# A change to a kernel

A Trainium2 kernel in raw Bass. Each change is traced through the code before it is run; then its result is given, and at the end why.

## The inputs

The reference program's inputs, by name, type and shape:

~~~text
x: float32 [2, 1024, 512]
ctx_1024: float32 [2, 2048, 512]
g_xattn: float32 [1]
g_ffn: float32 [1]
L0_xattn_cos: float32 [2048, 32]
L0_xattn_sin: float32 [2048, 32]
L0_xattn_ln_lat_g: float32 [512]
L0_xattn_ln_lat_b: float32 [512]
L0_xattn_ln_ctx_g: float32 [512]
L0_xattn_ln_ctx_b: float32 [512]
L0_xattn_Wq: float32 [512, 1024]
L0_xattn_Wkv: float32 [512, 2048]
L0_xattn_Wo: float32 [1024, 512]
L0_xattn_bo: float32 [512]
L0_ffn_rhs: float32 [512, 512]
~~~

## The kernel

This version passes the check below. Parts that the changes do not touch are left out, as marked.

~~~python
from contextlib import ExitStack
import concourse.bass as bass
from concourse import mybir
F32 = mybir.dt.float32
F32R = mybir.dt.float32r
BF16 = mybir.dt.bfloat16
ALU = mybir.AluOpType
ACT = mybir.ActivationFunctionType
AX = mybir.AxisListType
P = 128
BATCH = 2
NQ = 1024
NS = 2048
DIM = 512
HEADS = 16
DHEAD = 64
HALF = DHEAD // 2
INNER = HEADS * DHEAD
KT = DIM // P
CH = 512
CT = CH // P
# ... lines 22 to 24 left out
PAIRS = HEADS // 2
ALLPAIRS = BATCH * PAIRS
STEPS = NS // P
OT = INNER // P
SUM_ROWS = P // 4
EPS = 1e-5
# ... lines 31 to 33 left out
INT8_MAX = 127.0
ROUND = 12582912.0
# ... lines 36 to 52 left out
):
# ... lines 54 to 63 left out
    with ExitStack() as ctx:
        sb, _, sem = tools(nc, ctx)
        ident = sb("ident", [P, P])
        ident_bf = sb("ident_bf", [P, P], BF16)
# ... lines 68 to 70 left out
        gate_tanh = sb("gate_tanh", [P, 2])
# ... lines 72 to 84 left out
        def load_pair(sp, slot, b, quad, j, pair):
            for a in range(2):
                for part in range(2):
                    for half in range(2):
                        row = a * DHEAD + half * HALF
# ... lines 90 to 92 left out
            sp.dma_start(q_st[slot][:, :, :].bitcast(F32),
                         q_scr[b, bass.ds(pair * P, P), :, :]).then_inc(kqv_in[slot], 16)
# ... lines 95 to 104 left out
        late = Late(sb, sem, o_raw, o_out)
# ... lines 106 to 124 left out
        self.scale_row = sb("scale_row", [P, DIM])
# ... lines 126 to 146 left out
class PairEnds:
    def __init__(self, late, sum_scr, rec_scr, o_scr):
        self.late, self.sum_scr, self.rec_scr, self.o_scr = late, sum_scr, rec_scr, o_scr
    def store_sums(self, sp, n, half):
        late = self.late
# ... lines 152 to 154 left out
        late = self.late
# ... lines 156 to 159 left out
        late = self.late
# ... lines 161 to 164 left out
        late = self.late
# ... lines 166 to 169 left out
    def store_output(self, sp, n, half, b, pair):
        late = self.late
        cols = slice(half * CH, (half + 1) * CH)
# ... lines 173 to 175 left out
    def reciprocals(self, dve, n, half):
        late = self.late
        turn = 2 * n + half
        dve.wait_ge(late.sum_in[half], 16 * (n + 1))
        dve.tensor_tensor(late.sum_both[:, half, :, :], late.sum_sq[:, half, 0:2, :], late.sum_sq[:, half, 2:4, :],
                          ALU.add).then_inc(late.sum_joined, 1)
# ... lines 182 to 184 left out
        dve.reciprocal(late.rec_sq[:, half, :, :], late.sum_both[:, half, :, :]).then_inc(late.rec_made, 1)
    def normalise(self, eng, n, half):
        late = self.late
        cols = slice(half * CH, (half + 1) * CH)
# ... lines 189 to 195 left out
    def sb(name, shape, dt=F32):
        return ctx.enter_context(nc.sbuf_tensor(name, shape, dt))
    def ps(name, shape, dt=F32):
        return ctx.enter_context(nc.psum_tensor(name, shape, dt))
    def sem(name):
        return ctx.enter_context(nc.semaphore(name))
    return sb, ps, sem
def split_product(pe, acc, stationary, moving, waits=((), (), ())):
    terms = [(s, m) for a, b in ((0, 0), (1, 0), (0, 1))
             for s, m in zip(stationary[a], moving[b], strict=True)]
    for n, (s, m) in enumerate(terms):
# ... lines 207 to 209 left out
        last = pe.matmul(acc, s, m, start=(n == 0), stop=(n == len(terms) - 1))
    return last
def projections(nc, ctx, x, context, context_t, stat_scr, cos_t, sin_t, affines, wq, wkv, wo, rhs_t, rhs, q_scr, k_scr, v_scr,
                ident, ident_bf, ones, eps_col, g_xattn, g_ffn, gates, gate_tanh, w_stage, raw, tok, load_pair,
                v_stored, ready):
    sb, ps, sem = tools(nc, ctx)
# ... lines 216 to 218 left out
    spacer = sb("spacer", [P, 1])
    eps_sq = sb("eps_sq", [P, 1])
    warm = sb("warm", [P, 2])
    meanvar = sb("meanvar", [P, CT, 2])
    std = sb("std", [P, CT])
    rstd = sb("rstd", [P, CT])
# ... lines 225 to 257 left out
    turn_ps = ps("turn_ps", [P, KT, CH])
# ... lines 259 to 270 left out
    meanvar_made = sem("meanvar_made")
# ... lines 272 to 331 left out
    def slot_read(eng, n):
        if isinstance(n, int) and n < 2:
            return
        if isinstance(n, int) and n < QCH + 2:
# ... lines 336 to 340 left out
    def _(sp):
# ... lines 342 to 345 left out
        def load_rows(c, tok0):
            if isinstance(c, int) and c == 0:
# ... lines 348 to 350 left out
            sp.dma_start(raw[:, 0, :, :], context[bass.ds(tok0, CH), :].rearrange("(p t) d -> p t d", t=CT)
                         ).then_inc(raw_in[0], 16)
        def load_columns(c, slot, tok0):
            if isinstance(c, int) and c < 2:
# ... lines 355 to 357 left out
            sp.dma_start(ctok[slot], context_t[bass.ds(tok0, DIM), :].rearrange("(k p) c -> p k c", p=P)
                         ).then_inc(ctok_in[slot], 16)
        def spread_stats(c, slot, row):
            sp.wait_ge(ctx_rstd_made, c + 1)
            sp.dma_start(stat_scr[bass.ds(row, 2), :].rearrange("f (p t) -> p f t", t=CT), stat[:, slot, :, :]).then_inc(stat_stored, 16)
            sp.wait_ge(stat_stored, 16 * (c + 1))
            for f in range(2):
                sp.dma_start(rows[:, slot, f, :], stat_scr[bass.ds(row + f, 1), :].broadcast_to((P, CH))).then_inc(rows_in[slot], 16)
        def load_rope(c, slot, s0):
            if not isinstance(c, int) or c >= 2:
                sp.wait_ge(k_rotated, 2 * QUADS * (c - 1))
            for f, table in enumerate((cos_t, sin_t)):
                for j in range(4):
                    sp.dma_start(rope[j * HALF:(j + 1) * HALF, slot, f, :],
                                 table[:, bass.ds(s0, CH)]).then_inc(rope_in[slot], 16)
        def load_stage(w):
# ... lines 374 to 385 left out
            else:
                row = (w - 2) * P
                for k in range(2):
                    sp.dma_start(w_stage[:, s, k * INNER:(k + 1) * INNER],
                                 wkv[row:row + P, k * INNER:(k + 1) * INNER]).then_inc(stage_in[s], 16)
        def store_q(n, m):
# ... lines 392 to 394 left out
            for part, made, t in ((0, q_hi_made, q_hi), (1, q_lo_made, q_lo)):
                sp.wait_ge(made, g + 1)
                sp.dma_start(q_scr[b, m * P:(m + 1) * P, part, c0:c0 + CH],
# ... lines 398 to 402 left out
        def load_piece(i, wo_row, rhs_row):
            if isinstance(i, int) and i == 0:
# ... lines 405 to 407 left out
            sp.dma_start(wo_raw, wo[bass.ds(wo_row, P), :]).then_inc(wo_in, 16)
            sp.dma_start(rhs_raw[rhs_part, :], rhs[bass.ds(rhs_row, RHS_ROWS), :]).then_inc(rhs_in, 16)
        def store_piece(i, wo_row, rhs_row):
            sp.wait_ge(rhs_made, i + 1)
            sp.dma_start(ready.wo_scr[0, bass.ds(wo_row, P), :], wo_hi.bitcast(F32)).then_inc(ready.wo_stored, 16)
            sp.dma_start(ready.wo_scr[1, bass.ds(wo_row, P), :], wo_lo.bitcast(F32)).then_inc(ready.wo_stored, 16)
            sp.dma_start(ready.rhs_scr[bass.ds(rhs_row, RHS_ROWS), :], rhs_int[rhs_part, :]).then_inc(ready.rhs_stored, 16)
# ... lines 415 to 446 left out
        def store_v(c, t, tok0):
            sp.wait_ge(v_copied, CT * c + t + 1)
            sp.dma_start(v_scr[bass.ds(tok0 + t * P, P), :], v_out[:, t, :]).then_inc(v_stored[t], 16)
        def store_k(c, quad, b, s0, part):
            s = quad % 2
            made, t = ((k_hi_made, k_hi), (k_lo_made, k_lo))[part]
            sp.wait_ge(made, QUADS * c + quad + 1)
            for half in range(2):
                sp.dma_start(k_scr[b, quad, 2 * part + half, :, bass.ds(s0, CH)],
                             t[:, s, half, :].bitcast(F32)).then_inc(k_stored[s], 16)
        def context_chunk(c, slot, ahead, order=IN_TURN, following=True):
            row, tok2 = sp.snap(2 * c + 2), sp.snap((c + 2) * CH)
            wo_row, rhs_row = [[sp.snap((c + i) * size) for i in (1, 2)] for size in (P, RHS_ROWS)]
            b, s0, tok0 = sp.snap(c // 4), sp.snap((c % 4) * CH), sp.snap(c * CH)
            for what, j in order:
# ... lines 462 to 470 left out
                if j == 0 and following:
                    spread_stats(c + 1, 1 - slot, row)
# ... lines 473 to 494 left out
        sp.wait_ge(ready.wo_stored, 32 * OT)
# ... lines 496 to 502 left out
    def _(pool):
        pool.memset(ident[:, :], 0.0).then_inc(consts_set, 1)
        pool.memset(ident_bf[:, :], 0.0).then_inc(consts_set, 1)
# ... lines 506 to 509 left out
        for m in (ident, ident_bf):
            pool.affine_select(out=m[:, :], in_=m[:, :], compare_op=ALU.not_equal, fill=1.0, base=0,
                               pattern=[[-1, P]], channel_multiplier=1).then_inc(ident_set, 1)
        def split_wkv(w):
            pool.wait_ge(w_hi_made, w + 1)
            k = w - 2
            pool.tensor_tensor(wkv_lo[:, k, :], w_stage[:, w % WST, :], wkv_hi[:, k, :].bitcast(F32),
                               ALU.subtract).then_inc(wkv_lo_made, 1)
# ... lines 518 to 520 left out
    def _(act):
# ... lines 522 to 524 left out
        def split_weight(w):
# ... lines 526 to 528 left out
            act.activation(dst, w_stage[:, s, :], ACT.Copy).then_inc(w_hi_made, 1)
        def sqrt(n, part=CHUNK):
            tiles, _, meanvar_made, std_made, _, _ = part
            twice = isinstance(n, int) and n < QCH
            act.wait_ge(meanvar_made, turns_before(n, part) + 1)
            act.activation(std[:, tiles], meanvar[:, tiles, 1], ACT.Sqrt, bias=(eps_sq if twice else eps_col)[:, 0:1],
                           scale=1.0 + EPS if twice else 1.0).then_inc(std_made, 1)
        def affine(n):
            which = 0 if isinstance(n, int) and n < QCH else 2
            if not isinstance(n, int) or n >= 1:
                act.wait_ge(tok_lo_made, n)
            for k in range(KT):
                act.wait_ge(turned, KT * n + k + 1)
                act.activation(tok[:, k, :], turn_ps[:, k, :], ACT.Identity, bias=gains[:, which + 1, k:k + 1],
                               scale=gains[:, which, k:k + 1]).then_inc(affine_made, 1)
        def sqrt_rows(c, slot):
            act.wait_ge(ctx_aggregated, c + 1)
            act.activation(std[:, :], stat[:, slot, 1, :], ACT.Sqrt, bias=eps_col[:, 0:1]).then_inc(ctx_std_made, 1)
        def affine_columns(c, slot):
            act.wait_ge(scaled, c + 1)
            for k in range(KT):
                act.activation(ctok[slot][:, k, :], ctok[slot][:, k, :], ACT.Identity, bias=gains[:, 3, k:k + 1],
                               scale=gains[:, 2, k:k + 1]).then_inc(affine_made, 1)
# ... lines 552 to 555 left out
        def load_inverses():
            act.wait_ge(ready.scale_stored, 16)
            act.dma_start(inv_row[:, :], ready.scale_scr[1:2, :].broadcast_to((P, DIM))).then_inc(inv_row_in, 16)
# ... lines 559 to 566 left out
        def wo_high(i):
            act.wait_ge(wo_in, 16 * (i + 1))
            if not (isinstance(i, int) and i == 0):
                act.wait_ge(ready.wo_stored, 32 * i)
            act.activation(wo_hi, wo_raw, ACT.Copy).then_inc(wo_hi_made, 1)
# ... lines 572 to 578 left out
        for part in SINGLE:
            sqrt(0, part)
# ... lines 581 to 584 left out
        for n in range(QCH):
            for m in range(MT):
# ... lines 587 to 590 left out
                act.activation(q_hi[:, g % QSLOT, :], proj_ps[:, g % 4, :], ACT.Copy).then_inc(q_hi_made, 1)
# ... lines 592 to 613 left out
        def context_chunk(c, slot, ahead, order=IN_TURN):
            if ahead:
                sqrt_rows(c + 1, 1 - slot)
            for what, j in order:
                if what == "k":
                    if isinstance(c, int) and c == 0 and j == 0:
# ... lines 620 to 623 left out
                    if not (isinstance(c, int) and c == 0 and j < 2):
                        act.wait_ge(k_turning, QUADS * c + j - 1)
                    act.activation(k_raw[:, j % 2, :, :], banks(what, j, order), ACT.Copy).then_inc(k_copied, 1)
# ... lines 627 to 632 left out
                if not (isinstance(c, int) and c == 0):
                    act.wait_ge(v_stored[j], 16 * c)
                act.activation(v_out[:, j, :], banks(what, j, order), ACT.Copy).then_inc(v_copied, 1)
# ... lines 636 to 640 left out
        act.activation(gate_tanh[:, :], gates[:, :], ACT.Tanh)
# ... lines 642 to 644 left out
    def _(dve):
        def measure(n, slot, part=CHUNK):
            tiles, moments_made, meanvar_made, _, _, _ = part
            if part is CHUNK:
# ... lines 649 to 651 left out
            for t in range(CT)[tiles]:
                last = dve.bn_stats(moments[:, t, :], raw[:, slot, t, :])
            last.then_inc(moments_made, 1)
            dve.wait_ge(moments_made, turns_before(n, part) + 1)
            dve.memset(spacer[:, :], 0.0)
            for t in range(CT)[tiles]:
                last = dve.bn_aggr(meanvar[:, t, :], moments[:, t, :])
            last.then_inc(meanvar_made, 1)
        def normalise(n, slot, part=CHUNK):
            tiles, _, _, std_made, rstd_made, normed = part
            dve.wait_ge(std_made, turns_before(n, part) + 1)
            dve.reciprocal(rstd[:, tiles], std[:, tiles]).then_inc(rstd_made, 1)
            dve.wait_ge(rstd_made, turns_before(n, part) + 1)
            for t in range(CT)[tiles]:
                last = dve.tensor_scalar(raw[:, slot, t, :], raw[:, slot, t, :], meanvar[:, t, 0:1],
                                         rstd[:, t:t + 1], ALU.subtract, ALU.mult)
            last.then_inc(normed, 1)
        def measure_rows(c, slot):
            dve.wait_ge(raw_in[0], 16 * (c + QCH // 2))
            for t in range(CT):
                last = dve.bn_stats(moments[:, t, :], raw[:, 0, t, :])
            last.then_inc(ctx_moments_made, 1)
            if not (isinstance(c, int) and c < 2):
                dve.wait_ge(stat_stored, 16 * (c - 1))
            dve.wait_ge(ctx_moments_made, c + 1)
            dve.memset(spacer[:, :], 0.0)
            for t in range(CT):
                last = dve.bn_aggr(stat[:, slot, :, t], moments[:, t, :])
            last.then_inc(ctx_aggregated, 1)
        def invert_rows(c, slot):
            dve.wait_ge(ctx_std_made, c + 1)
            dve.reciprocal(stat[:, slot, 1, :], std[:, :]).then_inc(ctx_rstd_made, 1)
        def normalise_columns(c, slot):
# ... lines 685 to 687 left out
            dve.tensor_tensor(ctok[slot], ctok[slot], spread[0], ALU.subtract).then_inc(centred, 1)
            dve.wait_ge(centred, c + 1)
            dve.tensor_tensor(ctok[slot], ctok[slot], spread[1], ALU.mult).then_inc(scaled, 1)
        def rhs_column(i):
            dve.wait_ge(rhs_col_in, 16 * (i + 1))
            dve.tensor_reduce(rhs_amax[:, i:i + 1], rhs_col[:, :], AX.X, ALU.max,
                              apply_absolute_value=True).then_inc(rhs_amax_made, 1)
        def rhs_scale():
            dve.wait_ge(rhs_amax_made, KT)
            dve.tensor_scalar(rhs_scales[:, 0, :], rhs_amax[:, :], 1e-12, 1.0 / INT8_MAX, ALU.max,
                              ALU.mult).then_inc(rhs_scale_made, 1)
            dve.wait_ge(rhs_scale_made, 1)
            dve.reciprocal(rhs_scales[:, 1, :], rhs_scales[:, 0, :]).then_inc(rhs_inv_made, 1)
        def wo_low(i):
            dve.wait_ge(wo_hi_made, i + 1)
            dve.tensor_tensor(wo_lo, wo_raw, wo_hi.bitcast(F32), ALU.subtract).then_inc(wo_lo_made, 1)
        def rhs_integers(i):
            dve.wait_ge(rhs_in, 16 * (i + 1))
            if isinstance(i, int) and i == 0:
                dve.wait_ge(inv_row_in, 16)
            dve.tensor_tensor(rhs_raw[rhs_part, :], rhs_raw[rhs_part, :], inv_row[rhs_part, :], ALU.mult
                              ).then_inc(rhs_scaled, 1)
            dve.wait_ge(rhs_scaled, i + 1)
            dve.tensor_scalar(rhs_raw[rhs_part, :], rhs_raw[rhs_part, :], ROUND, ROUND + INT8_MAX, ALU.add, ALU.min
                              ).then_inc(rhs_rounded, 1)
            dve.wait_ge(rhs_rounded, i + 1)
            if not (isinstance(i, int) and i == 0):
                dve.wait_ge(ready.rhs_stored, 16 * i)
            dve.tensor_scalar(rhs_int[rhs_part, :], rhs_raw[rhs_part, :], ROUND - INT8_MAX, ROUND, ALU.max, ALU.subtract
                              ).then_inc(rhs_made, 1)
        def tok_split(n, slot, source):
            slot_read(dve, n)
            for half in range(2):
                part = slice(half * KT // 2, (half + 1) * KT // 2)
                dve.wait_ge(affine_made, KT * n + part.stop)
                last = dve.tensor_copy(tok_hi[:, slot, part, :], source[:, part, :])
            last.then_inc(tok_hi_made, 1)
            dve.wait_ge(tok_hi_made, n + 1)
            dve.tensor_tensor(tok_lo[:, slot, :, :], source[:, :, :], tok_hi[:, slot, :, :].bitcast(F32),
                              ALU.subtract).then_inc(tok_lo_made, 1)
        def wq_rest(w):
            dve.wait_ge(w_hi_made, w + 1)
            dve.tensor_tensor(wq_lo[:, w, :, :], w_stage[:, w, :].rearrange("p (t c) -> p t c", c=WQ_COLS),
                              wq_hi[:, w, :, :].bitcast(F32), ALU.subtract).then_inc(w_lo_made, 1)
        for i, part in enumerate(SINGLE):
            measure(0, 0, part)
# ... lines 734 to 740 left out
        for n in range(QCH):
            slot = (n + 1) % 2
            for m in range(MT):
                g = MT * n + m
                dve.wait_ge(q_hi_made, g + 1)
                dve.tensor_tensor(q_lo[:, g % QSLOT, :], proj_ps[:, g % 4, :],
                                  q_hi[:, g % QSLOT, :].bitcast(F32), ALU.subtract).then_inc(q_lo_made, 1)
# ... lines 748 to 768 left out
        def context_chunk(c, slot, ahead):
# ... lines 770 to 772 left out
            for j in range(QUADS):
# ... lines 774 to 776 left out
                for f, made in ((0, k_cos), (1, k_sin)):
                    last = dve.tensor_tensor(made[:, :, :], k_raw[:, s, :, :],
                                             rope[:, slot, f:f + 1, :].broadcast_to((P, 2, CH)), ALU.mult)
                last.then_inc(k_turning, 1)
                dve.wait_ge(k_turning, g + 1)
                if not (isinstance(c, int) and c == 0 and j < 2):
                    dve.wait_ge(k_lo_made, g - 1)
                dve.tensor_tensor(k_rot[:, s, 0, :], k_cos[:, 0, :], k_sin[:, 1, :], ALU.subtract).then_inc(k_rotated, 1)
                dve.tensor_tensor(k_rot[:, s, 1, :], k_cos[:, 1, :], k_sin[:, 0, :], ALU.add).then_inc(k_rotated, 1)
                dve.wait_ge(k_rotated, 2 * g + 2)
                if not (isinstance(c, int) and c == 0 and j < 2):
# ... lines 788 to 790 left out
                dve.tensor_tensor(k_lo[:, s, :, :], k_rot[:, s, :, :], k_hi[:, s, :, :].bitcast(F32),
                                  ALU.subtract).then_inc(k_lo_made, 1)
# ... lines 793 to 806 left out
    def _(pe):
        def turn(n, slot):
            pe.wait_ge(normed, n)
            for k in range(KT):
                pe.wait_ge(affine_made, KT * (n - 1) + k + 1)
                for t in range(CT):
                    last = pe.transpose(turn_ps[:, k, t * P:(t + 1) * P], raw[:, slot, t, k * P:(k + 1) * P],
                                        ident[:, :])
                last.then_inc(turned, 1)
# ... lines 816 to 818 left out
        def turn_singles():
            for t in range(CT):
                pe.wait_ge(front_normed, t + 1)
                for k in range(KT):
                    last = pe.transpose(turn_ps[:, k, t * P:(t + 1) * P], raw[:, 0, t, k * P:(k + 1) * P], ident[:, :])
                    if t == CT - 1:
                        last.then_inc(turned, 1)
# ... lines 826 to 829 left out
        for n in range(QCH):
            slot = n % 2
            for m in range(MT):
# ... lines 833 to 836 left out
                last = split_product(
# ... lines 838 to 841 left out
                last.then_inc(q_summed, 1)
# ... lines 843 to 846 left out
        def context_chunk(c, slot, ahead, order=IN_TURN):
            for what, j in order:
                if what == "k":
                    if order is K_AHEAD and j == 3:
                        pe.wait_ge(affine_made, KT * QCH)
                    elif not (isinstance(c, int) and c == 0 and j == 0):
                        pe.wait_ge(k_copied, QUADS * c + j)
                    for half in range(2):
                        if isinstance(c, int) and c == 0 and j == 0:
                            pe.wait_ge(q_lo_made, QCH * MT - 1 + half)
                        cols = (2 * j + half) * P
                        last = split_product(
                            pe, banks(what, j, order)[:, half, :],
                            [[w[:, k, cols:cols + P] for k in range(KT)] for w in (wkv_hi, wkv_lo)],
                            [[t[:, slot, k, :] for k in range(KT)] for t in (tok_hi, tok_lo)],
                            [[(tok_hi_made, c + QCH + 1)], [], [(tok_lo_made, c + QCH + 1)]])
                    last.then_inc(k_summed, 1)
                    continue
                if not (isinstance(c, int) and c == 0 and j == 0) and not (order is K_AHEAD and j == 3):
                    pe.wait_ge(v_copied, CT * c + j)
                for half in range(2):
                    cols = INNER + half * CH
                    last = split_product(
                        pe, banks(what, j, order)[:, half, :],
                        [[t[:, slot, k, j * P:(j + 1) * P] for k in range(KT)] for t in (tok_hi, tok_lo)],
                        [[w[:, k, cols:cols + CH] for k in range(KT)] for w in (wkv_hi, wkv_lo)])
                last.then_inc(v_summed, 1)
# ... lines 874 to 878 left out
def attention(nc, ctx, load_pair, k_st, q_st, v_st, kqv_in, v_stored, late, ends, gate_tanh, bo, ready,
              bo_row, o_scr, ones):
    sb, ps, sem = tools(nc, ctx)
# ... lines 882 to 884 left out
    HALF_BATCHES = BATCHES // 2
    BANKS = 3
# ... lines 887 to 904 left out
    def first(n, k=1):
        return isinstance(n, int) and n < k
# ... lines 907 to 916 left out
    def _(sp):
        def load(n, slot, b, pair):
            quad, j = sp.snap(pair // 2), sp.snap((pair % 2) * 2)
            if not first(n, 2):
                sp.wait_ge(valued, BATCHES * (n - 1))
            load_pair(sp, slot, b, quad, j, pair)
        def after(n, where, before, loading=None):
# ... lines 924 to 936 left out
        def load_prepared():
            sp.wait_ge(ready.wo_stored, 32 * OT)
            sp.wait_ge(ready.rhs_stored, 16 * OT)
            sp.wait_ge(ready.scale_stored, 16)
            sp.dma_start(bo_row[:, :], bo.broadcast_to((P, DIM))).then_inc(bo_in, 16)
            for part, tile in ((0, late.wo_hi), (1, late.wo_lo)):
                sp.dma_start(tile[:, :, :].bitcast(F32), ready.wo_scr[part].rearrange("(t p) n -> p t n", p=P)
# ... lines 944 to 946 left out
            sp.dma_start(late.scale_row[:, :], ready.scale_scr[0:1, :].broadcast_to((P, DIM))).then_inc(late.prepared_in, 16)
# ... lines 948 to 953 left out
        with sp.Fori(1, ALLPAIRS // 2 - 1) as i:
            for slot in range(2):
                n = 2 * i + slot
                here, last, ahead = [(sp.snap((n + d) // PAIRS), sp.snap((n + d) % PAIRS)) for d in (0, -1, 2)]
                after(n, here, last, (slot,) + ahead)
        n = ALLPAIRS - 2
        after(n, (BATCH - 1, PAIRS - 2), (BATCH - 1, PAIRS - 3))
        for half in range(2):
# ... lines 962 to 969 left out
    def _(pe):
        def scores(n, slot, b):
            if b == 0:
                pe.wait_ge(kqv_in[slot], KQV * (n // 2 + 1))
            for u in range(b * BATCH_UNITS, (b + 1) * BATCH_UNITS):
                half, s = divmod(u, STEPS)
                cols = slice(half * CH, (half + 1) * CH)
                if u >= BANKS:
                    pe.wait_ge(exped, UNITS * n + u - BANKS + 1)
                elif not first(n):
                    pe.wait_ge(exped, UNITS * n - (UNITS - 1 - u) % BANKS)
                for t, (k_part, q_part) in enumerate(TERMS):
                    for a in range(2):
                        rows = slice(a * DHEAD, (a + 1) * DHEAD)
                        last = pe.matmul(score_ps[:, u % BANKS, a, :], k_st[slot][rows, k_part, s * P:(s + 1) * P],
                                         q_st[slot][rows, q_part, cols], start=(t == 0), stop=(t == len(TERMS) - 1))
                last.then_inc(scored, 1)
        def values(n, slot, b):
            pe.wait_ge(clipped, BATCHES * n + b + 1)
            if b % HALF_BATCHES == 0 and not (first(n) and b == 0):
                pe.wait_ge(late.o_copied, 2 * n + b // HALF_BATCHES)
            for i in range(BATCH_UNITS):
                s = (b * BATCH_UNITS + i) % STEPS
                for a in range(2):
                    rows = slice(a * DHEAD, (a + 1) * DHEAD)
                    last = pe.matmul(value_ps[rows, :], v_st[slot][:, s, rows], prob[:, b % 2, i, a * CH:(a + 1) * CH],
                                     start=(s == 0), stop=(s == STEPS - 1))
            last.then_inc(valued, 1)
        def sums(n, half):
            pe.wait_ge(added, ADDS * (2 * n + half + 1))
            if not (first(n) and half == 0):
                pe.wait_ge(late.sum_copied, 2 * n + half)
            for j in range(2):
                for a in range(2):
                    row = (2 * j + a) * SUM_ROWS
                    last = pe.matmul(sum_ps[row:row + SUM_ROWS, :], ones[:, 0:SUM_ROWS], prob_sum[:, half, j, a, :],
                                     start=True, stop=True)
            last.then_inc(summed, 1)
        def pair(n, slot):
            for b in range(BATCHES):
# ... lines 1010 to 1012 left out
                elif not first(n):
                    values(n - 1, 1 - slot, BATCHES - 1)
                if b == 1 and not first(n):
# ... lines 1016 to 1022 left out
    def _(act):
        def exps(n, b):
            for u in range(b * BATCH_UNITS, (b + 1) * BATCH_UNITS):
                if u % BATCH_UNITS == 0 and not (first(n) and b < 2):
# ... lines 1027 to 1029 left out
                act.activation(prob[:, b % 2, u % BATCH_UNITS, :], score_ps[:, u % BANKS, :, :], ACT.Exp, scale=SCALE
                               ).then_inc(exped, 1)
        def copy_values(n, half):
            act.wait_ge(valued, BATCHES * n + HALF_BATCHES * (half + 1))
            if not first(n):
                act.wait_ge(late.o_made, 2 * n + half - 1)
            act.activation(late.o_raw[:, half * CH:(half + 1) * CH], value_ps[:, :], ACT.Copy).then_inc(late.o_copied, 1)
        def copy_sums(n, half):
            act.wait_ge(summed, 2 * n + half + 1)
            if not (first(n) and half == 0):
                act.wait_ge(late.sum_stored, 16 * (2 * n + half))
            act.activation(late.sum_row[:, :], sum_ps[:, :], ACT.Copy).then_inc(late.sum_copied, 1)
        def pair(n, slot):
            for b in range(BATCHES):
                if b == 1 and not first(n):
# ... lines 1045 to 1047 left out
                if b == 2 and not first(n):
# ... lines 1049 to 1052 left out
                if isinstance(n, int) and n == ALLPAIRS - 2 and b == 6:
                    act.wait_ge(bo_in, 16)
                    act.activation(late.bo_gated[:, :], bo_row[:, :], ACT.Copy, scale=gate_tanh[:, 0:1])
        all_pairs(act, pair)
        act.wait_ge(late.o_loaded[0], 16)
        act.activation(late.o_hi[:, 0, :, :], late.o_in[:, 0, :, :], ACT.Copy).then_inc(late.o_hi_made, 1)
# ... lines 1059 to 1061 left out
    def _(dve):
# ... lines 1063 to 1065 left out
            dve.tensor_scalar(tile, tile, CLIP_LOW, CLIP_HIGH, ALU.max, ALU.min).then_inc(clipped, 1)
        def add_probs(n, b):
            half, part = divmod(b, HALF_BATCHES)
            total = prob_sum[:, half, :, :, :].rearrange("p j a c -> p j (a c)")
            halves = [prob[:, b % 2, j:j + 2, :] for j in (0, 2)]
            before = ADDS * (2 * n + half) + 2 * part - 1
            dve.wait_ge(clipped, BATCHES * n + b + 1)
            if part == 0:
                if not first(n):
                    dve.wait_ge(summed, 2 * (n - 1) + half + 1)
                dve.tensor_tensor(total, halves[0], halves[1], ALU.add).then_inc(added, 1)
                return
            for j in range(2):
                dve.wait_ge(added, before + j)
                dve.tensor_tensor(total, total, halves[j], ALU.add).then_inc(added, 1)
        def pair(n, slot):
            for b in range(BATCHES):
                clip(n, b)
                add_probs(n, b)
                if b == 7 and not (isinstance(n, int) and n == ALLPAIRS - 1):
                    ends.reciprocals(dve, n, 0)
                if b == 1 and not first(n):
                    ends.normalise(dve, n - 1, 0)
                if b == 3 and not first(n):
                    ends.reciprocals(dve, n - 1, 1)
                if b == 5 and not first(n):
                    ends.normalise(dve, n - 1, 1)
        all_pairs(dve, pair)
def output(nc, ctx, x, o_scr, out, late, ends, gate_tanh, ident_bf, eps_col):
    sb, ps, sem = tools(nc, ctx)
    TILES = BATCH * NQ // P
    TPB = NQ // P
    DEPTH = 5
    PEELED = TPB
    LAST = ALLPAIRS - 1
    o_lo = sb("o_lo", [P, 2, OT, P], F32R)
    x_in = sb("x_in", [P, 2, DIM])
    x_bias = sb("x_bias", [P, 2, DIM])
    x_mid = sb("x_mid", [P, 4, DIM])
    y_clip = sb("y_clip", [P, DIM])
    unround = sb("unround", [P, 1])
    y_int = sb("y_int", [P, 2, DIM], BF16)
    y_qt = sb("y_qt", [P, 2, KT, P], BF16)
    moments = sb("moments3", [P, 6])
    spacer = sb("spacer3", [P, 1])
    warm = sb("warm3", [P, 1])
    meanvar = sb("meanvar3", [P, 2, 2])
    std = sb("std3", [P, 2, 1])
    rstd = sb("rstd3", [P, 1])
    amax = sb("amax", [P, 1])
    lscale = sb("lscale", [P, 1])
    linv = sb("linv", [P, 1])
    lgate = sb("lgate", [P, 4, 1])
    z = sb("z", [P, 2, DIM])
    res = sb("res", [P, 2, DIM])
    last_res = sb("last_res", [P, DIM])
    wo_ps = ps("wo_ps", [P, 2, DIM])
    turn_ps = ps("turn3_ps", [P, 2, 2 * KT, P], BF16)
    ffn_ps = ps("ffn_ps", [P, 2, DIM])
    y = ps("y", [P, DIM])
    y_round = ps("y_round", [P, DIM])
    x_loaded = [sem(f"x_loaded{i}") for i in range(2)]
    o_lo_made = sem("o_lo_made3")
    biased = sem("biased")
    attended = sem("attended")
    mid_made = sem("mid_made")
    chain = sem("chain")
    CHAIN = 8
    meanvar_made = sem("meanvar_made3")
    std_made = sem("std_made3")
    unround_set = sem("unround_set")
    int_made = sem("int_made")
    int_turned = sem("int_turned")
    qt_copied = sem("qt_copied")
    multiplied = sem("multiplied")
# ... lines 1141 to 1146 stand in the diff
        return isinstance(t, int) and t == TILES - 1
    def there(t):
        return not isinstance(t, int) or 0 <= t < TILES
    def all_turns(eng, turn):
        for t in range(PEELED):
            turn(t, [(t - k) % 2 for k in range(DEPTH + 1)])
        with eng.Fori(PEELED // 2, TILES // 2) as i:
            for j in range(2):
                turn(2 * i + j, [(j - k) % 2 for k in range(DEPTH + 1)])
        for t in range(TILES, TILES + DEPTH):
            turn(t, [(t - k) % 2 for k in range(DEPTH + 1)])
    def mid_slot(eng, t):
        return t % 4 if isinstance(t, int) else eng.snap(t % 4)
    block = ctx.enter_context(nc.Block())
    @block.sync
    def _(sp):
        def load_x(t, s, row):
            if not first(t, 2):
                sp.wait_ge(biased, t - 1)
            sp.dma_start(x_in[:, s, :], x[bass.ds(row, P), :]).then_inc(x_loaded[s], 16)
        def turn(t, slots):
            b, col, row = sp.snap(t // TPB), sp.snap((t % TPB) * P), sp.snap((t - 1) * P)
            s = slots[0]
            if there(t) and not first(t, 2):
                sp.wait_ge(o_lo_made, t - 1)
                sp.dma_start(late.o_in[:, s, :, :],
                             o_scr[b, :, bass.ds(col, P)].rearrange("(k p) n -> p k n", p=P)
                             ).then_inc(late.o_loaded[s], 16)
            if there(t - 1):
                load_x(t - 1, slots[1], row)
            if isinstance(t, int) and t == 1:
                ends.store_sums(sp, LAST, 1)
            if isinstance(t, int) and t == 2:
                ends.load_sums(sp, LAST, 1)
            if isinstance(t, int) and t in (4, 5):
                for half in range(2):
                    (ends.store_reciprocals if t == 4 else ends.load_reciprocals)(sp, LAST, half)
            if isinstance(t, int) and t == TPB - 1:
                for half in range(2):
                    ends.store_output(sp, LAST, half, BATCH - 1, PAIRS - 1)
# ... lines 1187 to 1194 stand in the diff
            terms = []
            if there(t - 1):
                s = slots[1]
                pe.wait_ge(late.o_hi_made, t)
                if not first(t - 1, 2):
                    pe.wait_ge(mid_made, t - 2)
                terms = [(o[:, s, k, :], w[:, k, :]) for o, w in
                         ((late.o_hi, late.wo_hi), (late.o_hi, late.wo_lo), (o_lo, late.wo_hi)) for k in range(OT)]
            def attend(part):
# ... lines 1204 to 1213 stand in the diff
                if not first(t - 3, 2):
                    pe.wait_ge(qt_copied, t - 4)
                for k in range(KT):
                    last = pe.transpose(turn_ps[:, s, k, :], y_int[:, s, k * P:(k + 1) * P], ident_bf[:, :])
# ... lines 1218 to 1224 stand in the diff
                    pe.wait_ge(z_made, t - 4)
                for k in range(KT):
                    last = pe.matmul(ffn_ps[:, s, :], y_qt[:, s, k, :], late.rhs_qt[:, k, :],
                                     start=(k == 0), stop=(k == KT - 1))
                last.then_inc(multiplied, 1)
        all_turns(pe, turn)
    @block.scalar
    def _(act):
        def turn(t, slots):
            if there(t) and not first(t):
                s = slots[0]
                act.wait_ge(late.o_loaded[s], 16 * (t // 2 + 1))
                if not first(t, 2):
                    act.wait_ge(attended, t - 1)
                act.activation(late.o_hi[:, s, :, :], late.o_in[:, s, :, :], ACT.Copy).then_inc(late.o_hi_made, 1)
            if there(t - 2):
# ... lines 1241 to 1271 stand in the diff
                dve.wait_ge(res_made, t - 5)
            dve.scalar_tensor_tensor(out=x_mid[:, s4, :], in0=wo_ps[:, s, :], scalar=gate_tanh[:, 0:1],
                                     in1=x_bias[:, s, :], op0=ALU.mult, op1=ALU.add).then_inc(mid_made, 1)
            dve.wait_ge(late.o_loaded[0], 16)
            dve.wait_ge(mid_made, t - 1)
            dve.bn_stats(moments[:, :], x_mid[:, s4, :]).then_inc(chain, 1)
            dve.wait_ge(chain, CHAIN * (t - 2) + 1)
            dve.memset(spacer[:, :], 0.0)
# ... lines 1280 to 1285 stand in the diff
            dve.scalar_tensor_tensor(out=z[:, s, :], in0=ffn_ps[:, s, :], scalar=lgate[:, s4, :],
                                     in1=late.scale_row[:, :], op0=ALU.mult, op1=ALU.mult).then_inc(z_made, 1)
        def quantise(t, slots):
            s, s4 = slots[2], mid_slot(dve, t - 2)
            base = CHAIN * (t - 2)
            dve.wait_ge(std_made, t - 1)
            dve.reciprocal(rstd[:, :], std[:, s, :]).then_inc(chain, 1)
            dve.wait_ge(chain, base + 2)
            dve.tensor_scalar(y[:, :], x_mid[:, s4, :], meanvar[:, s, 0:1], rstd[:, 0:1],
                              ALU.subtract, ALU.mult).then_inc(chain, 1)
            dve.wait_ge(chain, base + 3)
            dve.tensor_reduce(amax[:, :], y[:, :], AX.X, ALU.max, apply_absolute_value=True).then_inc(chain, 1)
# ... lines 1298 to 1303 stand in the diff
            dve.tensor_scalar(y_round[:, :], y[:, :], linv[:, 0:1], ROUND, ALU.mult, ALU.add).then_inc(chain, 1)
            dve.wait_ge(chain, base + 7)
            if not first(t - 2):
                dve.wait_ge(int_made, t - 2)
            dve.tensor_scalar(y_clip[:, :], y_round[:, :], ROUND + INT8_MAX, ROUND - INT8_MAX,
                              ALU.min, ALU.max).then_inc(chain, 1)
        def turn(t, slots):
            if there(t - 2):
                measure(t, slots)
# ... lines 1313 to 1325 stand in the diff
        def turn(t, slots):
            if there(t):
                s = slots[0]
                pool.wait_ge(late.o_hi_made, t + 1)
                pool.tensor_tensor(o_lo[:, s, :, :], late.o_in[:, s, :, :], late.o_hi[:, s, :, :].bitcast(F32),
                                   ALU.subtract).then_inc(o_lo_made, 1)
            if there(t - 1):
                s = slots[1]
                pool.wait_ge(x_loaded[s], 16 * ((t - 1) // 2 + 1))
# ... lines 1335 to 1351 stand in the diff
           L0_ffn_rhs):
    import numpy as np
    import concourse.bacc as bacc
    from concourse.bass_utils import run_bass_kernel_spmd
    wkv = np.asarray(L0_xattn_Wkv)
    wk = wkv[:, :INNER].reshape(DIM, QUADS, 4, 2, HALF).transpose(0, 1, 3, 2, 4).reshape(DIM, INNER)
    affines = np.stack([np.asarray(v).reshape(KT, P) for v in (
        L0_xattn_ln_lat_g, L0_xattn_ln_lat_b, L0_xattn_ln_ctx_g, L0_xattn_ln_ctx_b)]).transpose(2, 0, 1)
    arrays = {
        "x_dram": np.asarray(x).reshape(BATCH * NQ, DIM),
        "context_dram": np.asarray(ctx_1024).reshape(BATCH * NS, DIM),
        "context_t_dram": np.asarray(ctx_1024).reshape(CCH, CH, DIM).transpose(0, 2, 1).reshape(CCH * DIM, CH),
        "g_xattn_dram": np.asarray(g_xattn).reshape(1, 1),
        "g_ffn_dram": np.asarray(g_ffn).reshape(1, 1),
        "cos_dram": np.asarray(L0_xattn_cos).T,
        "sin_dram": np.asarray(L0_xattn_sin).T,
        "affines_dram": affines,
        "wq_dram": np.asarray(L0_xattn_Wq),
        "wkv_dram": np.concatenate([wk, wkv[:, INNER:]], axis=1),
        "wo_dram": np.asarray(L0_xattn_Wo),
        "bo_dram": np.asarray(L0_xattn_bo).reshape(1, DIM),
        "rhs_t_dram": np.asarray(L0_ffn_rhs).T,
        "rhs_dram": np.asarray(L0_ffn_rhs),
    }
    arrays = {name: np.ascontiguousarray(a) for name, a in arrays.items()}
    nc = bacc.Bacc("TRN2", target_bir_lowering=False, num_devices=1)
    args = [nc.dram_tensor(name, a.shape, mybir.dt.from_np(a.dtype), kind="ExternalInput").ap()
            for name, a in arrays.items()]
    result = nc.dram_tensor("out_dram", (BATCH * NQ, DIM), F32, kind="ExternalOutput").ap()
    flamingo_kernel(nc, *args, result)
    ran = run_bass_kernel_spmd(nc, [arrays], core_ids=[0])
    return ran.results[0]["out_dram"].reshape(BATCH, NQ, DIM)
~~~

## The check

Each version is built for the chip and then run in the instruction-level simulator with its race detector on. The run must end, and the outputs must be finite and agree with the reference within bounds. A version can fail by a data race, a semaphore race, a deadlock, NaN or inf, wrong values, a read of memory that it has not written, or a refusal by the build. The simulator fills memory that was never written with NaN and refuses most reads of bytes that still belong to an earlier tile.

## Change 1, to the kernel above

~~~diff
--- before.py
+++ after.py
@@ -1141,6 +1141,24 @@
     z_made = sem("z_made")
     res_made = sem("res_made")
     res_stored = [sem(f"res_stored{i}") for i in range(2)]
+    END = TILES - 1
+    ES = END % 2
+    HALVES = [slice(h * DIM // 2, (h + 1) * DIM // 2) for h in range(2)]
+    KHALVES = [range(h * KT // 2, (h + 1) * KT // 2) for h in range(2)]
+    end_moments = sb("end_moments", [P, 2, 6])
+    round_col = sb("round_col", [P, 1])
+    end_attended = sem("end_attended")
+    end_mid_made = sem("end_mid_made")
+    end_rounded = sem("end_rounded")
+    end_clipped = sem("end_clipped")
+    end_low_made = sem("end_low_made")
+    end_high_made = sem("end_high_made")
+    end_turned = sem("end_turned")
+    end_copied = sem("end_copied")
+    end_multiplied = sem("end_multiplied")
+    end_z_made = sem("end_z_made")
+    end_res_made = sem("end_res_made")
+    end_stored = sem("end_stored")
     def first(t, k=1):
         return isinstance(t, int) and t < k
     def is_last(t):
@@ -1187,8 +1205,14 @@
                 for half in range(2):
                     sp.wait_ge(late.o_stored[half], 16 * ALLPAIRS)
         all_turns(sp, turn)
+        for tile in (END - 2, END - 1):
+            sp.wait_ge(res_made, tile + 1)
+            sp.dma_start(out[tile * P:(tile + 1) * P, :], res[:, tile % 2, :]).then_inc(res_stored[tile % 2], 16)
+        sp.wait_ge(end_res_made, 1)
+        sp.dma_start(out[END * P:(END + 1) * P, HALVES[0]], last_res[:, HALVES[0]]).then_inc(end_stored, 16)
         for s in range(2):
-            sp.wait_ge(res_stored[s], 16 * TILES // 2)
+            sp.wait_ge(res_stored[s], 16 * (TILES // 2 - s))
+        sp.wait_ge(end_stored, 32)
     @block.tensor
     def _(pe):
         def turn(t, slots):
@@ -1204,10 +1228,31 @@
                 for n in part:
                     last = pe.matmul(wo_ps[:, slots[1], :], *terms[n], start=(n == 0), stop=(n == 3 * OT - 1))
                 return last
+            def attend_half(part, half):
+                for n in part:
+                    o, w = terms[n]
+                    last = pe.matmul(wo_ps[:, ES, HALVES[half]], o, w[:, HALVES[half]], start=False,
+                                     stop=(half == 1 and n == 3 * OT - 1))
+                return last
             if first(t - 1) and terms:
                 pe.wait_ge(late.prepared_in, 64)
             if terms:
                 attend(range(0, 2 * OT))
+            if is_last(t - 3):
+                for half in range(2):
+                    pe.wait_ge((end_low_made, end_high_made)[half], 1)
+                    for k in KHALVES[half]:
+                        last = pe.transpose(turn_ps[:, ES, k, :], y_int[:, ES, k * P:(k + 1) * P], ident_bf[:, :])
+                    last.then_inc(end_turned, 1)
+                pe.wait_ge(z_made, t - 4)
+                for half in range(2):
+                    for k in range(KT):
+                        if half == 0 and k % (KT // 2) == 0:
+                            pe.wait_ge(end_copied, 1 + k // (KT // 2))
+                        last = pe.matmul(ffn_ps[:, ES, HALVES[half]], y_qt[:, ES, k, :], late.rhs_qt[:, k, HALVES[half]],
+                                         start=(k == 0), stop=(k == KT - 1))
+                    last.then_inc(end_multiplied, 1)
+                return
             if there(t - 3):
                 s = slots[3]
                 pe.wait_ge(int_made, t - 2)
@@ -1218,7 +1263,11 @@
                 last.then_inc(int_turned, 1)
             if terms:
                 pe.wait_ge(o_lo_made, t)
-                attend(range(2 * OT, 3 * OT)).then_inc(attended, 1)
+                if is_last(t - 1):
+                    attend_half(range(2 * OT, 3 * OT), 0).then_inc(end_attended, 1)
+                    attend_half(range(2 * OT, 3 * OT), 1).then_inc(attended, 1)
+                else:
+                    attend(range(2 * OT, 3 * OT)).then_inc(attended, 1)
             if there(t - 3):
                 pe.wait_ge(qt_copied, t - 2)
                 if not first(t - 3, 2):
@@ -1241,31 +1290,63 @@
                 s = slots[2]
                 act.wait_ge(meanvar_made, t - 1)
                 act.activation(std[:, s, :], meanvar[:, s, 1:2], ACT.Sqrt, bias=eps_col[:, 0:1]).then_inc(std_made, 1)
-            if there(t - 3):
+            if is_last(t - 3):
+                act.wait_ge(multiplied, t - 4)
+                for half in range(2):
+                    act.wait_ge(end_turned, half + 1)
+                    part = slice(KHALVES[half].start, KHALVES[half].stop)
+                    act.activation(y_qt[:, ES, part, :], turn_ps[:, ES, part, :], ACT.Copy).then_inc(end_copied, 1)
+            elif there(t - 3):
                 s = slots[3]
                 act.wait_ge(int_turned, t - 2)
                 if not first(t - 3, 2):
                     act.wait_ge(multiplied, t - 4)
                 act.activation(y_qt[:, s, :, :], turn_ps[:, s, 0:KT, :], ACT.Copy).then_inc(qt_copied, 1)
-            if there(t - 2):
+            if is_last(t - 2):
+                act.wait_ge(chain, CHAIN * (t - 2) + 6)
+                act.activation(y_round[:, HALVES[1]], y[:, HALVES[1]], ACT.Identity, scale=linv[:, 0:1],
+                               bias=round_col[:, 0:1]).then_inc(end_rounded, 1)
+                act.wait_ge(chain, CHAIN * (t - 1))
+                act.wait_ge(int_turned, t - 3)
+                act.activation(y_int[:, ES, HALVES[0]], y_clip[:, HALVES[0]], ACT.Identity, bias=unround[:, 0:1]
+                               ).then_inc(end_low_made, 1)
+            elif there(t - 2):
                 s = slots[2]
                 act.wait_ge(chain, CHAIN * (t - 1))
                 if not first(t - 2, 2):
                     act.wait_ge(int_turned, t - 3)
                 act.activation(y_int[:, s, :], y_clip[:, :], ACT.Identity, bias=unround[:, 0:1]).then_inc(int_made, 1)
-            if there(t - 5):
+            if there(t - 5) and not (isinstance(t, int) and t - 5 >= END - 2):
                 s = slots[5]
                 row = act.snap((t - 5) * P)
                 act.wait_ge(res_made, t - 4)
-                act.dma_start(out[bass.ds(row, P), :], last_res[:, :] if is_last(t - 5) else res[:, s, :]
-                              ).then_inc(res_stored[s], 16)
-        act.wait_ge(unround_set, 1)
+                act.dma_start(out[bass.ds(row, P), :], res[:, s, :]).then_inc(res_stored[s], 16)
+            if is_last(t - 5):
+                act.wait_ge(end_res_made, 2)
+                act.dma_start(out[END * P:(END + 1) * P, HALVES[1]], last_res[:, HALVES[1]]).then_inc(end_stored, 16)
+        act.wait_ge(unround_set, 2)
         act.activation(warm[:, :], eps_col[:, :], ACT.Sqrt)
         all_turns(act, turn)
     @block.vector
     def _(dve):
         def measure(t, slots):
             s, s4 = slots[2], mid_slot(dve, t - 2)
+            if is_last(t - 2):
+                dve.wait_ge(biased, t - 1)
+                dve.wait_ge(res_made, t - 5)
+                for half, (done, made, count) in enumerate(((end_attended, end_mid_made, 1), (attended, mid_made, t - 1))):
+                    cols = HALVES[half]
+                    dve.wait_ge(done, count)
+                    dve.scalar_tensor_tensor(out=x_mid[:, s4, cols], in0=wo_ps[:, s, cols], scalar=gate_tanh[:, 0:1],
+                                             in1=x_bias[:, s, cols], op0=ALU.mult, op1=ALU.add).then_inc(made, 1)
+                    dve.wait_ge(made, count)
+                    last = dve.bn_stats(end_moments[:, half, :], x_mid[:, s4, cols])
+                last.then_inc(chain, 1)
+                dve.wait_ge(chain, CHAIN * (t - 2) + 1)
+                dve.memset(spacer[:, :], 0.0)
+                dve.bn_aggr(meanvar[:, s, :], end_moments[:, :, :].rearrange("p h m -> p (h m)")
+                            ).then_inc(meanvar_made, 1)
+                return
             dve.wait_ge(attended, t - 1)
             dve.wait_ge(biased, t - 1)
             if not first(t - 2, 4):
@@ -1280,6 +1361,17 @@
             dve.bn_aggr(meanvar[:, s, :], moments[:, :]).then_inc(meanvar_made, 1)
         def finish(t, slots):
             s, s4 = slots[4], mid_slot(dve, t - 4)
+            if is_last(t - 4):
+                dve.wait_ge(res_made, t - 5)
+                for half, cols in enumerate(HALVES):
+                    dve.wait_ge(end_multiplied, half + 1)
+                    dve.scalar_tensor_tensor(out=z[:, s, cols], in0=ffn_ps[:, s, cols], scalar=lgate[:, s4, :],
+                                             in1=late.scale_row[:, cols], op0=ALU.mult, op1=ALU.mult
+                                             ).then_inc(end_z_made, 1)
+                    dve.wait_ge(end_z_made, half + 1)
+                    dve.tensor_tensor(last_res[:, cols], z[:, s, cols], x_mid[:, s4, cols], ALU.add
+                                      ).then_inc(end_res_made, 1)
+                return
             dve.wait_ge(multiplied, t - 3)
             if not first(t - 4, 2):
                 dve.wait_ge(res_made, t - 5)
@@ -1298,6 +1390,22 @@
             dve.wait_ge(chain, base + 4)
             dve.tensor_scalar(lscale[:, :], amax[:, :], 1e-12, 1.0 / INT8_MAX, ALU.max, ALU.mult).then_inc(chain, 1)
             dve.wait_ge(chain, base + 5)
+            if is_last(t - 2):
+                dve.reciprocal(linv[:, :], lscale[:, :]).then_inc(chain, 1)
+                dve.wait_ge(chain, base + 6)
+                dve.tensor_scalar(y_round[:, HALVES[0]], y[:, HALVES[0]], linv[:, 0:1], ROUND, ALU.mult, ALU.add
+                                  ).then_inc(chain, 1)
+                dve.wait_ge(int_made, t - 2)
+                for half, (done, count, made) in enumerate(((chain, base + 7, chain), (end_rounded, 1, end_clipped))):
+                    dve.wait_ge(done, count)
+                    dve.tensor_scalar(y_clip[:, HALVES[half]], y_round[:, HALVES[half]], ROUND + INT8_MAX,
+                                      ROUND - INT8_MAX, ALU.min, ALU.max).then_inc(made, 1)
+                dve.wait_ge(end_clipped, 1)
+                dve.wait_ge(int_turned, t - 3)
+                dve.tensor_scalar(y_int[:, ES, HALVES[1]], y_clip[:, HALVES[1]], ROUND, None, ALU.subtract
+                                  ).then_inc(end_high_made, 1)
+                dve.tensor_scalar(lgate[:, s4, :], lscale[:, :], gate_tanh[:, 1:2], None, ALU.mult)
+                return
             dve.tensor_scalar(lgate[:, s4, :], lscale[:, :], gate_tanh[:, 1:2], None, ALU.mult)
             dve.reciprocal(linv[:, :], lscale[:, :]).then_inc(chain, 1)
             dve.wait_ge(chain, base + 6)
@@ -1313,13 +1421,10 @@
             if isinstance(t, int) and t == 3:
                 for half in range(2):
                     ends.reciprocals(dve, LAST, half)
-            ending = isinstance(t, int) and t == TILES + 1
-            if there(t - 4) and not ending:
+            if there(t - 4):
                 finish(t, slots)
             if there(t - 2):
                 quantise(t, slots)
-            if ending:
-                finish(t, slots)
         all_turns(dve, turn)
     @block.gpsimd
     def _(pool):
@@ -1335,17 +1440,17 @@
                 if not first(t - 1, 2):
                     pool.wait_ge(mid_made, t - 2)
                 pool.tensor_tensor(x_bias[:, s, :], x_in[:, s, :], late.bo_gated[:, :], ALU.add).then_inc(biased, 1)
-            if there(t - 4):
+            if there(t - 4) and not is_last(t - 4):
                 s, s4 = slots[4], mid_slot(pool, t - 4)
                 pool.wait_ge(z_made, t - 3)
-                if not first(t - 4, 2) and not is_last(t - 4):
+                if not first(t - 4, 2):
                     pool.wait_ge(res_stored[s], 16 * ((t - 4) // 2))
-                pool.tensor_tensor(last_res[:, :] if is_last(t - 4) else res[:, s, :], z[:, s, :], x_mid[:, s4, :],
-                                   ALU.add).then_inc(res_made, 1)
+                pool.tensor_tensor(res[:, s, :], z[:, s, :], x_mid[:, s4, :], ALU.add).then_inc(res_made, 1)
             if isinstance(t, int) and t == 5:
                 for half in range(2):
                     ends.normalise(pool, LAST, half)
         pool.memset(unround[:, :], -ROUND).then_inc(unround_set, 1)
+        pool.memset(round_col[:, :], ROUND).then_inc(unround_set, 1)
         all_turns(pool, turn)
 def kernel(x, ctx_1024, g_xattn, g_ffn, L0_xattn_cos, L0_xattn_sin, L0_xattn_ln_lat_g, L0_xattn_ln_lat_b,
            L0_xattn_ln_ctx_g, L0_xattn_ln_ctx_b, L0_xattn_Wq, L0_xattn_Wkv, L0_xattn_Wo, L0_xattn_bo,
~~~

### Trace

1. Hunks in order.
   - Names: END, ES, HALVES, KHALVES; SBUF `end_moments`, `round_col`; twelve `end_*` semaphores.
   - SP: stores tiles END-2 and END-1 from `res`, and the first half of `last_res`; new final waits.
   - PE: `attend_half` on `wo_ps`; last tile's transposes into `turn_ps` and matmuls into `ffn_ps` in halves.
   - ACT: last `y_qt` copies in halves, `y_round` high half, `y_int` low half, second half of the output store.
   - DVE: halved measure, finish and quantise for the last tile; `lgate` moved to the end; `finish` always before `quantise`.
   - Pool: no add for the last tile; memset of `round_col`.

2. Numbers. TILES = 2*1024/128 = 16, END = 15, ES = 1, DEPTH = 5. `all_turns` runs 0..7 peeled, 8..15 in the loop and 16..20 after. Tile 15 is attended at t=16, measured and quantised at 17, multiplied at 18, finished at 19, stored at 20. All of these t are ints, so `is_last` fires exactly there. HALVES = 0:256 and 256:512; KHALVES = 0,1 and 2,3.

3. Output counts. SP waits `res_made` 14 and 15 for tiles 13 and 14. ACT now skips t-5 >= 13, so it stores tiles 0..12. `res_stored[0]`: tiles 0..14 even, 8 stores, 128 = 16*(8-0). `res_stored[1]`: tiles 1..13 odd, 7 stores, 112 = 16*(8-1). Pool for tile 14 waits 16*7, given by the even tiles 0..12; for tile 13 it waits 16*6, given by 1..11. SP's own stores need that pool work first, so they cannot fill those waits early. `end_stored` has two DMAs and one wait, for 32. These close.

4. Does a wait hang? At t=17 DVE runs measure, then `finish` for tile 13, which waits `multiplied` 14 from PE at t=16. That needs `int_made` 14 from ACT at t=16's turn or earlier, hence quantise of tile 13 at t=15. There is no loop. ACT at t=17 copies tile 14's transposes before waiting for chain; PE at t=17 needs `int_made` 15, raised by ACT at t=16. At t=18 PE waits `z_made` 14, raised by DVE at t=17. No cycle among the printed waits.

5. Chain counts for tile 15, base 120: bn_stats 121, rstd 122, y 123, amax 124, lscale 125, linv 126, low `y_round` 127, low `y_clip` 128. ACT waits CHAIN*15+6 = 126 for `linv` and 128 for the clip. High `y_clip` raises `end_clipped` instead. Eight increments are kept.

6. SBUF hazards. `y_clip` overwrite waits `int_made` 15, so tile 14 was read. `y_int` slot 1 waits `int_turned` 14 on both writers. `y_qt` slot 1 waits `multiplied` 14. `x_mid` slot 3 waits `res_made` 12, tile 11. `z` slot 1 waits `res_made` 14, tile 13. `round_col` is written by pool before ACT's `unround_set` 2. `end_moments` has both halves written before chain 121. These hold. `y_int` high half written by DVE as bf16 goes to SBUF, which is legal.

7. Accumulation. At t=16, `attend(range(0, 16))` starts the bank over 512 columns; `attend_half(..., 0)` and `(..., 1)` then add terms 16..23 with `start=False`. Every column gets 24 terms. In `ffn_ps`, half 1 opens with `start=(k == 0)`, which clears bits over the whole bank but leaves the data; half 0 is already complete. Values stay right if nothing overlaps.

8. Who touches the bank of `wo_ps[:, 1, :]` after `end_attended`? `wo_ps` is [P, 2, 512] fp32, 2048 bytes a slot, so each slot is one bank and both halves share it. PE: `attend_half(range(2 * OT, 3 * OT), 0).then_inc(end_attended, 1)`, followed at once by eight matmuls into columns 256:512. DVE at t=17: `dve.wait_ge(done, count)` with `end_attended` 1, then reads `wo_ps[:, s, cols]` with s = (17-2)%2 = 1, columns 0:256. `biased` 16 and `res_made` 12 do not depend on the second PE half. Nothing orders this read against the PE writes. The Trainium skill, page "PSUM — Partial Sum Buffer", says two engines on one bank and quadrant collide even at disjoint columns, and that the chip does not arbitrate. The old form waited for `attended`, after all matmuls.

9. Same question for `ffn_ps[:, 1, :]`: `end_multiplied` 1 rises after half 0, and PE proceeds directly to the four matmuls of half 1 in the same 2 KiB bank while DVE reads half 0 for `z`. Nothing in PE's half 1 waits for `end_z_made`. The same conflict.

10. `y` and `y_round` are one bank each. After chain 126 DVE reads `y` low and writes `y_round` low, while ACT reads `y` high and writes `y_round` high, also released by 126. Both engines are in both banks with no wait between them. `turn_ps` slot 1 is also one bank (8*128*2 = 2048 bytes): ACT copies k 0,1 after `end_turned` 1, and PE writes k 2,3 once `end_high_made` is up. Another possible overlap.

11. Does `lgate` for tile 15 still have an ordered reader? The write is now the last quantise instruction, with no increment. Its reader is `finish` at t=19, on DVE, after waits on `res_made` 14 and `end_multiplied`. `end_multiplied` comes from `end_high_made`, raised before the `lgate` write, and from `z_made` 14, earlier too. So no semaphore covers this write. The skill's VectorE page says the DRAIN does not make same-engine read-after-write safe, though one intervening DVE op removed the stale read, and tile 14's `finish` intervenes at t=18. A weaker finding, of the same class.

12. Weighing: counts, slots and values hold, and the halved pipeline should end. The overlap in step 8 is met first in the last tile and follows directly from the release point; steps 9 and 10 repeat it on three more banks. The forecast is an unordered access to a PSUM bank, reported as a data race. The remaining doubt is whether the detector judges disjoint columns of a bank.

Verdict before the run: it fails with a data race (chance of passing: 17 in 100).

### Result

The version failed with a data race.

~~~text
PsumBankConflict: PSUM bank conflict (core 0): DVE READ(wo_ps) and the earlier PE WRITE(wo_ps) both use PSUM bank 1, partitions 0-31, and nothing orders them: the earlier instruction is PE instruction #6774 and engine DVE is only synchronized with PE instructions through #6766.
Prior Instruction I-7865 :  PE Matmult out=[dt.float32@wo_ps_set+768:[[1024, 128], [1, 256]]] in=[dt.float32r@wo_hi_set+3840:[[4096, 128], [1, 256]], dt.float32r@o_lo_set+1920:[[2048, 128], [1, 128]]] start_tensor_calc=False stop_tensor_calc=True tile_size=(128, 128) tile_position=(0, 0)  update:S[attended]++1
Current Instruction I-8426 : DVE TensorScalarPtr wait:S[end_attended]>=1 out=[dt.float32@x_mid_set+1536:[[2048, 128], [1, 256]]] in=[dt.float32@wo_ps_set+512:[[1024, 128], [1, 256]], dt.float32@gate_tanh_set:[[2, 128], [1, 1]], dt.float32@x_bias_set+512:[[1024, 128], [1, 256]]] op0=AluOpType.mult reverse0=False op1=AluOpType.add reverse1=False apply_transpose=False is_tensor_scalar_addr=False is_scalar_tensor_tensor=True is_tensor_tensor_scan=False negate_second_output=False  update:S[end_mid_made]++1
~~~

## Trying a fix

Step 8 found this fault: PE #6774, the last half-1 matmul in bank 1, stands past #6766, the half-0 matmul through which DVE is ordered by `end_attended`. Steps 9 and 10 name the same slip in the other banks. Concurrent halves need separate banks; step 11's `lgate` write needs a covering increment.

~~~diff
--- before.py
+++ after.py
@@ -1232,23 +1232,30 @@
                 for n in part:
                     o, w = terms[n]
-                    last = pe.matmul(wo_ps[:, ES, HALVES[half]], o, w[:, HALVES[half]], start=False,
-                                     stop=(half == 1 and n == 3 * OT - 1))
+                    last = pe.matmul(wo_ps[:, (ES + half) % 2, HALVES[half]], o, w[:, HALVES[half]], start=(n == 0),
+                                     stop=(n == 3 * OT - 1))
                 return last
             if first(t - 1) and terms:
                 pe.wait_ge(late.prepared_in, 64)
             if terms:
-                attend(range(0, 2 * OT))
+                if is_last(t - 1):
+                    for half in range(2):
+                        pe.wait_ge(mid_made, t - 2 + half)
+                        attend_half(range(0, 2 * OT), half)
+                else:
+                    attend(range(0, 2 * OT))
             if is_last(t - 3):
                 for half in range(2):
                     pe.wait_ge((end_low_made, end_high_made)[half], 1)
                     for k in KHALVES[half]:
-                        last = pe.transpose(turn_ps[:, ES, k, :], y_int[:, ES, k * P:(k + 1) * P], ident_bf[:, :])
+                        last = pe.transpose(turn_ps[:, (ES + half) % 2, k, :], y_int[:, ES, k * P:(k + 1) * P],
+                                            ident_bf[:, :])
                     last.then_inc(end_turned, 1)
-                pe.wait_ge(z_made, t - 4)
                 for half in range(2):
+                    pe.wait_ge(z_made, t - 4 + half)
                     for k in range(KT):
                         if half == 0 and k % (KT // 2) == 0:
                             pe.wait_ge(end_copied, 1 + k // (KT // 2))
-                        last = pe.matmul(ffn_ps[:, ES, HALVES[half]], y_qt[:, ES, k, :], late.rhs_qt[:, k, HALVES[half]],
+                        last = pe.matmul(ffn_ps[:, (ES + half) % 2, HALVES[half]], y_qt[:, ES, k, :],
+                                         late.rhs_qt[:, k, HALVES[half]],
                                          start=(k == 0), stop=(k == KT - 1))
                     last.then_inc(end_multiplied, 1)
@@ -1296,5 +1303,6 @@
                     act.wait_ge(end_turned, half + 1)
                     part = slice(KHALVES[half].start, KHALVES[half].stop)
-                    act.activation(y_qt[:, ES, part, :], turn_ps[:, ES, part, :], ACT.Copy).then_inc(end_copied, 1)
+                    act.activation(y_qt[:, ES, part, :], turn_ps[:, (ES + half) % 2, part, :], ACT.Copy
+                                   ).then_inc(end_copied, 1)
             elif there(t - 3):
                 s = slots[3]
@@ -1304,6 +1312,6 @@
                 act.activation(y_qt[:, s, :, :], turn_ps[:, s, 0:KT, :], ACT.Copy).then_inc(qt_copied, 1)
             if is_last(t - 2):
-                act.wait_ge(chain, CHAIN * (t - 2) + 6)
-                act.activation(y_round[:, HALVES[1]], y[:, HALVES[1]], ACT.Identity, scale=linv[:, 0:1],
+                act.wait_ge(chain, CHAIN * (t - 2) + 7)
+                act.activation(y[:, HALVES[1]], y[:, HALVES[1]], ACT.Identity, scale=linv[:, 0:1],
                                bias=round_col[:, 0:1]).then_inc(end_rounded, 1)
                 act.wait_ge(chain, CHAIN * (t - 1))
@@ -1338,5 +1346,5 @@
                     cols = HALVES[half]
                     dve.wait_ge(done, count)
-                    dve.scalar_tensor_tensor(out=x_mid[:, s4, cols], in0=wo_ps[:, s, cols], scalar=gate_tanh[:, 0:1],
+                    dve.scalar_tensor_tensor(out=x_mid[:, s4, cols], in0=wo_ps[:, (s + half) % 2, cols], scalar=gate_tanh[:, 0:1],
                                              in1=x_bias[:, s, cols], op0=ALU.mult, op1=ALU.add).then_inc(made, 1)
                     dve.wait_ge(made, count)
@@ -1366,5 +1374,5 @@
                 for half, cols in enumerate(HALVES):
                     dve.wait_ge(end_multiplied, half + 1)
-                    dve.scalar_tensor_tensor(out=z[:, s, cols], in0=ffn_ps[:, s, cols], scalar=lgate[:, s4, :],
+                    dve.scalar_tensor_tensor(out=z[:, s, cols], in0=ffn_ps[:, (s + half) % 2, cols], scalar=lgate[:, s4, :],
                                              in1=late.scale_row[:, cols], op0=ALU.mult, op1=ALU.mult
                                              ).then_inc(end_z_made, 1)
@@ -1399,11 +1407,11 @@
                 for half, (done, count, made) in enumerate(((chain, base + 7, chain), (end_rounded, 1, end_clipped))):
                     dve.wait_ge(done, count)
-                    dve.tensor_scalar(y_clip[:, HALVES[half]], y_round[:, HALVES[half]], ROUND + INT8_MAX,
+                    dve.tensor_scalar(y_clip[:, HALVES[half]], (y_round, y)[half][:, HALVES[half]], ROUND + INT8_MAX,
                                       ROUND - INT8_MAX, ALU.min, ALU.max).then_inc(made, 1)
+                dve.tensor_scalar(lgate[:, s4, :], lscale[:, :], gate_tanh[:, 1:2], None, ALU.mult)
                 dve.wait_ge(end_clipped, 1)
                 dve.wait_ge(int_turned, t - 3)
                 dve.tensor_scalar(y_int[:, ES, HALVES[1]], y_clip[:, HALVES[1]], ROUND, None, ALU.subtract
                                   ).then_inc(end_high_made, 1)
-                dve.tensor_scalar(lgate[:, s4, :], lscale[:, :], gate_tanh[:, 1:2], None, ALU.mult)
                 return
             dve.tensor_scalar(lgate[:, s4, :], lscale[:, :], gate_tanh[:, 1:2], None, ALU.mult)
~~~

Half 1 of `wo_ps`, `turn_ps` and `ffn_ps` uses slot 0 after tile 14's readers: `mid_made` 15, `qt_copied` 15 and `z_made` 15, all raised without the waiting PE work. ACT takes bank `y` after chain 127, while DVE clips from `y_round`. `lgate` precedes `end_high_made`. No PSUM space or semaphore is added. The remaining risks are a hidden ordering gap in left-out lines and the in-place activation, both judged small. Chance of passing: 84 in 100.

The patched version passed the check.

The pass confirms the `wo_ps` cure: each last-tile half now has its own bank, and DVE still starts at `end_attended`. Nothing was run on a chip. The edits for `turn_ps`, `ffn_ps`, `y` and `lgate` passed only together, so none is proven alone. Some overlap is given up. ACT's high-half rounding now waits for chain 127, so it no longer runs beside DVE's low-half rounding. PE's half-1 matmuls of the last tile now also wait for tile 14's readers, `mid_made` 15 for `wo_ps` and `z_made` 15 for `ffn_ps`, where change 1 waited only for 14.

## Why change 1 failed

The deciding rule comes from the message and the Trainium skill's page "PSUM — Partial Sum Buffer": two engines must be ordered per bank and quadrant, even on disjoint columns. Before the change, `dve.wait_ge(attended, t - 1)` protected the read, because `attended` rose after all 24 terms.

A chip could be harmed too. The page reports that overlapping accesses raise `PSUM_COLLISION` and that colliding reads mostly return wrong data. No chip run of this kernel is shown.

The trace in hindsight. Step 8 decided it, and the message confirms its bank, engines and release point. Step 12 is false where it says "steps 9 and 10 repeat it on three more banks". They name four: `ffn_ps` slot 1, `y`, `y_round` and `turn_ps` slot 1. The result settles the doubt about disjoint columns for the checker. The conflicts of steps 9 and 10 were never reported, because the run stopped at `wo_ps`; the patched version removes them with the first. The `lgate` doubt of step 11 was not reported either. The patched version moves that write ahead of `end_high_made`, so its pass does not tell whether the old place was faulty. No step rested on left-out lines.

To carry over. When a PSUM result is split into column halves so that a reader can start early, compute the bank and quadrants of each half. Check that every access another engine makes to the same bank and quadrant, not only to the same columns, is ordered either before the read or after it.
